# Start-up order of the node pass: SP load order, and where VectorE builds the split per-type tables relative to the first node step

A Trainium2 kernel in raw Bass, reviewed for correctness before it was run.

## The reference

~~~python
import numpy as np
import jax
import jax.numpy as jnp
def _softmax(x, axis=-1):
    return jax.nn.softmax(x, axis=axis)
def _gelu(x):
    return jax.nn.gelu(x, approximate=True)
def _silu(x):
    return jax.nn.silu(x)
def _sigmoid(x):
    return jax.nn.sigmoid(x)
def _layernorm(x, axis=-1, eps=1e-05):
    m = jnp.mean(x, axis=axis, keepdims=True)
    v = jnp.var(x, axis=axis, keepdims=True)
    return (x - m) / jnp.sqrt(v + eps)
def _scatter_add(tgt, idx, src, axis=0):
    return tgt.at[idx].add(src)
def _segment_sum(src, seg, n):
    return jax.ops.segment_sum(src, seg, n)
kernel_name = 'mk_gnn_preln_d1_gnn_r64_8986c4'
def setup_inputs(seed: int=0):
    np.random.seed(seed)
    _w = jnp.asarray
    def _rec_inputs():
        import jax
        import jax.numpy as jnp
        _gk = jax.random.key(seed)
        x = -8.776e-05 + 1 * jax.random.normal(jax.random.fold_in(_gk, 1), (50000, 128), jnp.float32)
        src = jax.random.randint(jax.random.fold_in(_gk, 2), (25000,), 0, 50000, jnp.int32)
        dst = jax.random.randint(jax.random.fold_in(_gk, 3), (25000,), 0, 50000, jnp.int32)
        _o = jnp.argsort(dst, stable=True)
        src = src[_o]
        dst = dst[_o]
        edge_type_4 = jax.random.randint(jax.random.fold_in(_gk, 12), (25000,), 0, 4, jnp.int32)
        node_type_3 = jax.random.randint(jax.random.fold_in(_gk, 13), (50000,), 0, 3, jnp.int32)
        return (x, src, dst, edge_type_4, node_type_3)
    x, src, dst, edge_type_4, node_type_3 = _rec_inputs()
    def _L0_gnn_setup():
        import jax, jax.numpy as jnp
        import numpy as np
        import math
        N, E, D, T, R, H = (625, 10000, 128, 3, 4, 8)
        DK = D // H
        def _hgt_forward(node_inp, node_type, edge_index, edge_type, Wk, bk, Wq, bq, Wv, bv, Wa, ba, rel_pri, rel_att, rel_msg, skip, ln_g, ln_b):
            n = node_inp.shape[0]
            out_dim = Wk.shape[2]
            n_heads, d_k = (rel_att.shape[1], rel_att.shape[2])
            sqrt_dk = math.sqrt(d_k)
            rng = jnp.arange(n)
            def type_proj(W, b):
                all_t = jnp.einsum('ni,tio->tno', node_inp, W) + b[:, None, :]
                return all_t[node_type, rng]
            k = type_proj(Wk, bk)
            q = type_proj(Wq, bq)
            v = type_proj(Wv, bv)
            src, dst = (edge_index[0], edge_index[1])
            q_e = q[dst].reshape(-1, n_heads, d_k)
            k_e = k[src].reshape(-1, n_heads, d_k)
            v_e = v[src].reshape(-1, n_heads, d_k)
            k_rot = jnp.zeros_like(k_e)
            msg = jnp.zeros_like(v_e)
            n_rel = rel_att.shape[0]
            for r in range(n_rel):
                m = (edge_type == r)[:, None, None]
                k_rot = k_rot + jnp.where(m, jnp.einsum('ehd,hdf->ehf', k_e, rel_att[r]), 0.0)
                msg = msg + jnp.where(m, jnp.einsum('ehd,hdf->ehf', v_e, rel_msg[r]), 0.0)
            att = (q_e * k_rot).sum(-1) * rel_pri[edge_type] / sqrt_dk
            seg_max = jax.ops.segment_max(att, dst, num_segments=n)
            seg_max = jnp.where(jnp.isfinite(seg_max), seg_max, 0.0)
            ex = jnp.exp(att - seg_max[dst])
            denom = jax.ops.segment_sum(ex, dst, num_segments=n)[dst] + 1e-16
            alpha = ex / denom
            out_e = (msg * alpha[:, :, None]).reshape(-1, out_dim)
            aggr = jax.ops.segment_sum(out_e, dst, num_segments=n)
            h = jax.nn.gelu(aggr, approximate=False)
            trans_all = jnp.einsum('no,top->tnp', h, Wa) + ba[:, None, :]
            trans = trans_all[node_type, rng]
            a = jax.nn.sigmoid(skip)[node_type][:, None]
            res = trans * a + node_inp * (1.0 - a)
            mu = res.mean(-1, keepdims=True)
            var = ((res - mu) ** 2).mean(-1, keepdims=True)
            normed = (res - mu) * jax.lax.rsqrt(var + 1e-05)
            return normed * ln_g[node_type] + ln_b[node_type]
        key = jax.random.key(seed)
        ks = jax.random.split(key, 16)
        glorot = lambda k, shape, fan: jax.random.normal(k, shape, jnp.float32) * math.sqrt(2.0 / fan)
        inp = {'node_inp': jax.random.normal(ks[0], (N, D), jnp.float32), 'node_type': jax.random.randint(ks[1], (N,), 0, T), 'edge_index': jax.random.randint(ks[2], (2, E), 0, N), 'edge_type': jax.random.randint(ks[3], (E,), 0, R), 'Wk': glorot(ks[4], (T, D, D), 2 * D), 'bk': jnp.zeros((T, D), jnp.float32), 'Wq': glorot(ks[5], (T, D, D), 2 * D), 'bq': jnp.zeros((T, D), jnp.float32), 'Wv': glorot(ks[6], (T, D, D), 2 * D), 'bv': jnp.zeros((T, D), jnp.float32), 'Wa': glorot(ks[7], (T, D, D), 2 * D), 'ba': jnp.zeros((T, D), jnp.float32), 'rel_pri': jnp.ones((R, H), jnp.float32), 'rel_att': glorot(ks[8], (R, H, DK, DK), 2 * DK), 'rel_msg': glorot(ks[9], (R, H, DK, DK), 2 * DK), 'skip': jnp.ones((T,), jnp.float32), 'ln_g': jnp.ones((T, D), jnp.float32), 'ln_b': jnp.zeros((T, D), jnp.float32)}
        return inp
    _L0_gnn_all = _L0_gnn_setup()
    _L0_gnn_in = {k: v for k, v in _L0_gnn_all.items() if k in ('Wk', 'bk', 'Wq', 'bq', 'Wv', 'bv', 'Wa', 'ba', 'rel_pri', 'rel_att', 'rel_msg', 'skip', 'ln_g', 'ln_b')}
    del _L0_gnn_all
    return {'x': x, 'src': src, 'dst': dst, 'edge_type_4': edge_type_4, 'node_type_3': node_type_3, 'L0_gnn_Wk': _L0_gnn_in['Wk'], 'L0_gnn_bk': _L0_gnn_in['bk'], 'L0_gnn_Wq': _L0_gnn_in['Wq'], 'L0_gnn_bq': _L0_gnn_in['bq'], 'L0_gnn_Wv': _L0_gnn_in['Wv'], 'L0_gnn_bv': _L0_gnn_in['bv'], 'L0_gnn_Wa': _L0_gnn_in['Wa'], 'L0_gnn_ba': _L0_gnn_in['ba'], 'L0_gnn_rel_pri': _L0_gnn_in['rel_pri'], 'L0_gnn_rel_att': _L0_gnn_in['rel_att'], 'L0_gnn_rel_msg': _L0_gnn_in['rel_msg'], 'L0_gnn_skip': _L0_gnn_in['skip'], 'L0_gnn_ln_g': _L0_gnn_in['ln_g'], 'L0_gnn_ln_b': _L0_gnn_in['ln_b']}
def reference(x, src, dst, edge_type_4, node_type_3, L0_gnn_Wk, L0_gnn_bk, L0_gnn_Wq, L0_gnn_bq, L0_gnn_Wv, L0_gnn_bv, L0_gnn_Wa, L0_gnn_ba, L0_gnn_rel_pri, L0_gnn_rel_att, L0_gnn_rel_msg, L0_gnn_skip, L0_gnn_ln_g, L0_gnn_ln_b):
    import jax
    import jax.numpy as jnp
    def _L0_gnn_ref(node_inp, node_type, edge_index, edge_type, Wk, bk, Wq, bq, Wv, bv, Wa, ba, rel_pri, rel_att, rel_msg, skip, ln_g, ln_b):
        import jax, jax.numpy as jnp
        import numpy as np
        import math
        N, E, D, T, R, H = (625, 10000, 128, 3, 4, 8)
        DK = D // H
        def _hgt_forward(node_inp, node_type, edge_index, edge_type, Wk, bk, Wq, bq, Wv, bv, Wa, ba, rel_pri, rel_att, rel_msg, skip, ln_g, ln_b):
            n = node_inp.shape[0]
            out_dim = Wk.shape[2]
            n_heads, d_k = (rel_att.shape[1], rel_att.shape[2])
            sqrt_dk = math.sqrt(d_k)
            rng = jnp.arange(n)
            def type_proj(W, b):
                all_t = jnp.einsum('ni,tio->tno', node_inp, W) + b[:, None, :]
                return all_t[node_type, rng]
            k = type_proj(Wk, bk)
            q = type_proj(Wq, bq)
            v = type_proj(Wv, bv)
            src, dst = (edge_index[0], edge_index[1])
            q_e = q[dst].reshape(-1, n_heads, d_k)
            k_e = k[src].reshape(-1, n_heads, d_k)
            v_e = v[src].reshape(-1, n_heads, d_k)
            k_rot = jnp.zeros_like(k_e)
            msg = jnp.zeros_like(v_e)
            n_rel = rel_att.shape[0]
            for r in range(n_rel):
                m = (edge_type == r)[:, None, None]
                k_rot = k_rot + jnp.where(m, jnp.einsum('ehd,hdf->ehf', k_e, rel_att[r]), 0.0)
                msg = msg + jnp.where(m, jnp.einsum('ehd,hdf->ehf', v_e, rel_msg[r]), 0.0)
            att = (q_e * k_rot).sum(-1) * rel_pri[edge_type] / sqrt_dk
            seg_max = jax.ops.segment_max(att, dst, num_segments=n)
            seg_max = jnp.where(jnp.isfinite(seg_max), seg_max, 0.0)
            ex = jnp.exp(att - seg_max[dst])
            denom = jax.ops.segment_sum(ex, dst, num_segments=n)[dst] + 1e-16
            alpha = ex / denom
            out_e = (msg * alpha[:, :, None]).reshape(-1, out_dim)
            aggr = jax.ops.segment_sum(out_e, dst, num_segments=n)
            h = jax.nn.gelu(aggr, approximate=False)
            trans_all = jnp.einsum('no,top->tnp', h, Wa) + ba[:, None, :]
            trans = trans_all[node_type, rng]
            a = jax.nn.sigmoid(skip)[node_type][:, None]
            res = trans * a + node_inp * (1.0 - a)
            mu = res.mean(-1, keepdims=True)
            var = ((res - mu) ** 2).mean(-1, keepdims=True)
            normed = (res - mu) * jax.lax.rsqrt(var + 1e-05)
            return normed * ln_g[node_type] + ln_b[node_type]
        return _hgt_forward(node_inp, node_type, edge_index, edge_type, Wk, bk, Wq, bq, Wv, bv, Wa, ba, rel_pri, rel_att, rel_msg, skip, ln_g, ln_b)
    edge_index = jnp.stack([src, dst])
    h = jnp.maximum(_layernorm(x, axis=-1), 0.0)
    x = x + _L0_gnn_ref(h, node_type_3, edge_index, edge_type_4, L0_gnn_Wk, L0_gnn_bk, L0_gnn_Wq, L0_gnn_bq, L0_gnn_Wv, L0_gnn_bv, L0_gnn_Wa, L0_gnn_ba, L0_gnn_rel_pri, L0_gnn_rel_att, L0_gnn_rel_msg, L0_gnn_skip, L0_gnn_ln_g, L0_gnn_ln_b)
    return x
_drawn_inputs = setup_inputs
def setup_inputs(seed=0):
    import zlib
    import numpy as np
    out = dict(_drawn_inputs(seed))
    spreads = {'L0_gnn_bk': (0.0, 0.8),
     'L0_gnn_bq': (0.0, 0.8),
     'L0_gnn_bv': (0.0, 0.1),
     'L0_gnn_ba': (0.0, 0.1),
     'L0_gnn_rel_pri': (1.0, 0.6),
     'L0_gnn_skip': (1.0, 0.2),
     'L0_gnn_ln_g': (1.0, 0.2),
     'L0_gnn_ln_b': (0.0, 0.1)}
    factors = {}
    for name, (base, spread) in spreads.items():
        noise = np.random.default_rng([zlib.crc32(name.encode()), seed]).standard_normal(out[name].shape)
        drawn = base * np.exp(spread * noise) if base else spread * noise
        out[name] = jnp.asarray(drawn.astype(out[name].dtype))
    for name, factor in factors.items():
        out[name] = (out[name] * factor).astype(out[name].dtype)
    return out
~~~

## The kernel before

This version passed the check below.

Parts that the change does not touch are left out, as marked.

~~~python
import math
import concourse.bass as bass
from concourse import mybir
from contextlib import ExitStack
F32 = mybir.dt.float32
BF16 = mybir.dt.bfloat16
I32 = mybir.dt.int32
ALU = mybir.AluOpType
ACT = mybir.ActivationFunctionType
P = 128
G = 4
W = P * G
LN_EPS = 1e-05
DEN_EPS = 1e-16
FAR = 1e30
EXP_LN_SET = 6
SKIP_ROW = 1 << 16
PARTS = 3
class Step:
    def __init__(self, first, ring, trip=0):
        self.first, self.ring, self.trip = first, ring, trip
        self.c = first + ring * trip
        self.slot = first % ring
        self.round = first // ring + trip
    def back(self, k):
        return Step(self.first - k, self.ring, self.trip)
def gnn_layer(nc, x, src, dst, etype, ntype, Wk, bk, Wq, bq, Wv, bv, Wa, ba,
              rel_pri, rel_att, rel_msg, skip, ln_g, ln_b, table, out):
    N, D = x.shape
    E = src.shape[0]
    T = Wk.shape[0]
    R, H, DK, _ = rel_att.shape
    ROW = table.shape[1]
    TAB = PARTS * T
    assert D == P and H * DK == D
    X0 = 8
    XC = slice(X0, X0 + D)
    C_RSTD, C_BIAS, C_RSTD_KEEP, C_BIAS_KEEP = range(X0 + D, X0 + D + 4)
    assert TAB <= 2 * X0 and C_BIAS_KEEP < ROW
    NG = 2 * G
    TURN = NG * TAB
    NW = P * NG
    NB = -(-N // NW)
    NC = -(-E // W)
    NT = NC * G
    E_LAST = E - (NC - 1) * W
    LO = min(NT, P)
    HI = NT - LO
    FULL = E // P
    REST = E - FULL * P
    RING = 4
    ctx = ExitStack()
    with ctx:
        def sb(name, shape, dt=F32):
            return ctx.enter_context(nc.sbuf_tensor(name, shape, dt))
        sems = {}
        def sem(name):
            if name not in sems:
                sems[name] = ctx.enter_context(nc.semaphore(name))
# ... lines 60 to 68 left out
        NTAB = 6
        tab = sb("tab", [TAB, NTAB, D])
        tab16 = sb("tab16", [TAB, NTAB, D], BF16)
        part_mask = sb("part_mask", [TAB, PARTS])
        type_of_row = sb("type_of_row", [TAB, P])
        spread_type = sb("spread_type", [TAB, P], BF16)
        gate_row = sb("gate_row", [TAB, 3])
        gate = sb("gate", [P, 4, T])
        minus_half = sb("minus_half", [P, NG])
# ... lines 78 to 101 left out
        hd_keep = carve(1)
        rows = sb("rows", [P, RING * NG * ROW])
        assert (NB - 1) % RING == 0
        rows16 = rows[:].bitcast(BF16)
        xa = rows[:].rearrange("p (s g d) -> p s g d", s=RING, g=NG)
        xa16 = rows16.rearrange("p (s g d) -> p s g d", s=RING, g=NG)
        xs = rows[:, NG * ROW:(NG + 2 * G) * ROW].rearrange("p (s g d) -> p s g d", s=2, g=G)
        xd = rows[:, (NG + 2 * G) * ROW:].rearrange("p (s g d) -> p s g d", s=RING, g=G)
        xs16 = rows16[:, 2 * NG * ROW:2 * (NG + 2 * G) * ROW].rearrange("p (s g d) -> p s g d", s=2, g=G)
        xd16 = rows16[:, 2 * (NG + 2 * G) * ROW:].rearrange("p (s g d) -> p s g d", s=RING, g=G)
        done_rows = sb("done_rows", [P, 2 * NG * D])
        oa = done_rows[:].rearrange("p (s g d) -> p s g d", s=2, g=NG)
        oe = done_rows[:].rearrange("p (s g d) -> p s g d", s=RING, g=G)
        tab_r1, tab_r2 = (done_rows[0:TAB, k * NTAB * D:(k + 1) * NTAB * D].rearrange("p (n d) -> p n d", n=NTAB)
                          for k in range(2))
        nt_all = sb("nt_all", [P, NB * NG], I32)
# ... lines 118 to 124 left out
        hc = sb("hc", [P, 2, NG, D])
        hot_t = sb("hot_t", [TAB, RING, 2, W], BF16)
        nm = sb("nm", [P, NG, D])
        rows_f = nm[:].rearrange("p g d -> p (g d)")[:, 0:6 * P].rearrange("p (a k e) -> p a k e", a=2, k=3)
        tab_hi, tab_mid = (hc[0:TAB, k].rearrange("p g d -> p (g d)")[:, 0:NTAB * D // 2].bitcast(BF16)
                           .rearrange("p (n d) -> p n d", n=NTAB) for k in range(2))
        tab_lo = nm[0:TAB].rearrange("p g d -> p (g d)")[:, 0:NTAB * D // 2].bitcast(BF16)\
            .rearrange("p (n d) -> p n d", n=NTAB)
        icur = sb("icur", [P, 2, 2, G], I32)
        scur = sb("scur", [P, RING, G], I32)
        hs = sb("hs", [P, G, D])
        hd = sb("hd", [P, G, D])
        tyb_s = sb("tyb_s", [P, W], BF16)
        tyb_d = sb("tyb_d", [P, RING, W], BF16)
        etb = sb("etb", [P, 2, W], I32)
        dstb = sb("dstb", [P, 2, W + 1], I32)
        step = sb("step", [P, W], I32)
        cut = sb("cut", [P, 2, W])
        top = sb("top", [P, W + 1])
        run = sb("run", [P, 2, W])
        yge2 = sb("yge2", [P, 2, W])
        psum = [ctx.enter_context(nc.psum_tensor(f"bank{i}", [P, W], F32)) for i in range(8)]
        RES_BANKS = ((psum[0], psum[1]), (psum[4], psum[5]))
        block = ctx.enter_context(nc.Block())
        def after(eng, name, value):
            if not isinstance(value, int) or value > 0:
                eng.wait_ge(sem(name), value)
        def hold(eng, name):
            eng.sem_inc(sem(name), 1)
        W_LOADS = 16 * (4 + 2 + H)
        HEAD = 2 * RING
        def steps(eng, body, n, depth):
            trips = (n - 2 - HEAD) // RING
            for j in range(HEAD):
                body(Step(j, RING))
            with eng.Fori(0, trips) as i:
                for u in range(RING):
                    body(Step(HEAD + u, RING, i))
            for j in range(HEAD + trips * RING, n + depth):
                body(Step(j, RING))
        def node_steps(eng, body):
            steps(eng, body, NB, 2)
        def edge_steps(eng, body):
            steps(eng, body, NC, 3)
        def live(s, k, n):
            return not isinstance(s.c, int) or 0 <= s.c - k < n
        def flat(t):
            return t.rearrange("p g d -> p (g d)")
        TAB_A, TAB_G, TAB_B, TAB_K, TAB_V, TAB_Q = range(NTAB)
        @block.sync
        def _(sp):
            def load_x(base, s):
                sp.dma_start(xa[:, s.slot, :, XC], x[bass.ds(base, NW), :].rearrange("(p j) d -> p j d", j=NG))\
                    .then_inc(sem(f"x_in{s.slot}"), 16)
            sp.dma_start(nt_all[:, (NB - 1) * NG:], ntype[N - NW:N].rearrange("(p j) -> p j", j=NG))\
                .then_inc(sem("types_in"), 16)
            sp.dma_start(nt_all[:, 0:(NB - 1) * NG].rearrange("p (b j) -> p b j", j=NG),
                         ntype[0:(NB - 1) * NW].rearrange("(b p j) -> p b j", p=P, j=NG)).then_inc(sem("types_in"), 16)
            ahead = 2
            for b in range(ahead):
                load_x(b * NW, Step(b, RING))
            sp.dma_start(gate[:, 0, :], skip.rearrange("(a t) -> a t", a=1).to_broadcast([P, T]))\
                .then_inc(sem("gates_in"), 16)
            for part in range(PARTS):
                sp.dma_start(gate_row[part * T:(part + 1) * T, 0:1], skip.rearrange("(t a) -> t a", a=1))\
                    .then_inc(sem("gates_in"), 16)
            for part in range(PARTS):
                for k, v in enumerate((ba, ln_g, ln_b, bk, bv, bq)):
                    sp.dma_start(tab[part * T:(part + 1) * T, k, :], v).then_inc(sem("tab_in"), 16)
            sp.wait_ge(sem("cleared"), 1)
            for k, (v, shift) in enumerate(((src, 0), (dst, 0), (dst, 1))):
                sp.dma_start(rows_i[0:LO, 0, k, :],
                             v[shift:shift + LO * P].rearrange("(t e) -> t e", e=P)).then_inc(sem("index_in"), 16)
                n = FULL - LO if REST or not shift else FULL - LO - 1
                sp.dma_start(rows_i[0:n, 1, k, :],
                             v[shift + LO * P:shift + (LO + n) * P].rearrange("(t e) -> t e", e=P))\
                    .then_inc(sem("index_in"), 16)
                tail = v[shift + (LO + n) * P:E]
                sp.dma_start(rows_i[n:n + 1, 1, k, 0:tail.shape[0]],
                             tail.rearrange("(t e) -> t e", t=1)).then_inc(sem("index_in"), 16)
            w = sem("weights_in")
            for dst_w, src_w in ((wk, Wk), (wq, Wq), (wv, Wv), (wa, Wa)):
                sp.dma_start(dst_w[:, :, :], src_w.rearrange("t i o -> i t o")).then_inc(w, 16)
            for dst_w, src_w in ((att_c, rel_att), (msg_c, rel_msg)):
                sp.dma_start(dst_w[:, :, :], src_w.rearrange("r h d f -> (h d) r f")).then_inc(w, 16)
            for h in range(H):
                sp.dma_start(pri[h * DK:(h + 1) * DK, :],
                             rel_pri[:, h:h + 1].rearrange("r a -> a r").to_broadcast([DK, R]),
                             allow_slow_non_contiguous=True).then_inc(w, 16)
            def store(name, rows_out, sbuf, base, slot):
                sp.dma_start(rows_out[bass.ds(base, NW), :].rearrange("(p j) d -> p j d", j=NG), sbuf)\
                    .then_inc(sem(f"{name}{slot}"), 16)
            def node_body(s):
                if live(s, 0, NB):
                    after(sp, "n_sc1", s.c + 1)
                    after(sp, "n_type", s.c + 1)
                    last = isinstance(s.c, int) and s.c == NB - 1
                    if last:
                        q = s.back(1)
                        sp.wait_ge(sem(f"t_out{q.slot}"), 16 * (q.round + 1))
                    store("t_out", table, xa[:, s.slot], N - NW if last else s.c * NW, s.slot)
                if live(s, -ahead, NB):
                    f = s.back(-ahead)
                    after(sp, "n_xb", 2 * (f.c - RING + 1))
                    after(sp, f"t_out{f.slot}", 16 * f.round)
                    load_x(min(f.c * NW, N - NW) if isinstance(f.c, int) else f.c * NW, f)
                if isinstance(s.c, int) and s.c == NB:
                    for slot in range(RING):
                        sp.wait_ge(sem(f"t_out{slot}"), 16 * len(range(slot, NB, RING)))
                    sp.sem_inc(sem("table_stored"), 1)
                if live(s, 2, NB):
                    p = s.back(2)
                    after(sp, "n_out", 2 * (p.c + 1))
                    last = isinstance(p.c, int) and p.c == NB - 1
                    if last:
                        q = p.back(1)
                        sp.wait_ge(sem(f"o_out{q.slot % 2}"), 16 * len(range(q.slot % 2, q.c + 1, 2)))
                    store("o_out", out, oa[:, p.slot % 2], N - NW if last else p.c * NW, p.slot % 2)
            node_steps(sp, node_body)
            for slot in range(2):
# ... lines 245 to 264 left out
        def _(pool):
# ... lines 266 to 272 left out
            pool.memset(head_ones[:], 1.0).then_inc(sem("pool_prep"), 1)
            pool.memset(part_mask[:], 1.0).then_inc(sem("pool_prep"), 1)
            pool.wait_ge(sem("pool_prep"), 4)
            for t in (ident, ident16):
# ... lines 277 to 279 left out
            pool.affine_select(out=ho, in_=ho, compare_op=ALU.is_ge, fill=0.0, base=0,
                               pattern=[[-DK, H], [0, DK]], channel_multiplier=1).then_inc(sem("pool_prep"), 1)
            pool.affine_select(out=part_mask[:], in_=part_mask[:], compare_op=ALU.is_ge, fill=0.0, base=0,
                               pattern=[[-T, PARTS]], channel_multiplier=1).then_inc(sem("pool_prep"), 1)
            pool.wait_ge(sem("pool_prep"), 6)
            pool.affine_select(out=part_mask[:], in_=part_mask[:], compare_op=ALU.is_ge, fill=0.0, base=T - 1,
                               pattern=[[T, PARTS]], channel_multiplier=-1).then_inc(sem("const"), 1)
            pool.affine_select(out=ho, in_=ho, compare_op=ALU.is_ge, fill=0.0, base=DK - 1,
                               pattern=[[DK, H], [0, DK]], channel_multiplier=-1).then_inc(sem("const"), 1)
            pool.iota(type_of_row[:], pattern=[[0, P]], base=0, channel_multiplier=1,
                      allow_small_or_imprecise_dtypes=True).then_inc(sem("const"), 1)
            def linker(name, base):
                k = [0]
                def link(ins):
                    k[0] += 1
                    ins.then_inc(sem(name), 1)
                    after(pool, name, base + k[0])
                    hold(pool, "pool_turns")
                return link
            def norm1(s):
                col = lambda c: xa[:, s.slot, :, c]
                keep = keep_n[:, bass.ds(s.c * NG, NG)]
                link = linker("pool_n1", 4 * s.c)
                link(pool.tensor_scalar(sc1[:, 0], mv1[:, :, 1], LN_EPS, None, ALU.add))
                link(pool.tensor_tensor(col(C_RSTD), sc1[:, 0], minus_half[:], ALU.pow))
                pool.tensor_tensor(col(C_RSTD_KEEP), col(C_RSTD), keep, ALU.mult)
                link(pool.tensor_tensor(sc1[:, 1], mv1[:, :, 0], col(C_RSTD), ALU.mult))
                link(pool.tensor_scalar(col(C_BIAS), sc1[:, 1], -1.0, None, ALU.mult))
                pool.tensor_tensor(col(C_BIAS_KEEP), col(C_BIAS), keep, ALU.mult).then_inc(sem("n_sc1"), 1)
            def norm2(s, n, mv, sc, link, done):
                link(pool.tensor_scalar(sc[:, 0, 0:n], mv[:, 0:n, 1], LN_EPS, None, ALU.add))
                link(pool.tensor_tensor(sc[:, 1, 0:n], sc[:, 0, 0:n], minus_half[:, 0:n], ALU.pow))
                link(pool.tensor_tensor(sc[:, 2, 0:n], mv[:, 0:n, 0], sc[:, 1, 0:n], ALU.mult))
                pool.tensor_scalar(sc[:, 3, 0:n], sc[:, 2, 0:n], -1.0, None, ALU.mult).then_inc(sem(done), 1)
            pool.wait_ge(sem("keep_ready"), 1)
            def node_body(s):
# ... lines 316 to 326 left out
            def gathers(s, k):
                for g in range(G):
                    pool.indirect_dma_start(
                        out=xd[:, s.slot, g, :] if k else xs[:, s.slot % 2, g, :], out_offset=None, in_=table,
                        in_offset=bass.IndirectOffsetOnAxis(ap=icur[:, s.slot % 2, k, g:g + 1], axis=0))\
                        .then_inc(sem(f"g_{'sd'[k]}{s.slot}"), 16)
# ... lines 333 to 344 left out
            pool.wait_ge(sem("n_xb"), 2 * (NB - 1))
            gather_indices(Step(0, RING))
            gathers(Step(0, RING), 0)
            gathers(Step(0, RING), 1)
            def edge_body(s):
                n = s.back(-1)
                if live(s, 2, NC):
                    a = s.back(2)
                    after(pool, "e_top", a.c + 1)
                    hold(pool, "pool_turns")
                    pool.tensor_tensor(from_left, top[:, 0:W], cut[:, a.slot % 2], ALU.add).then_inc(sem("e_left"), 1)
                if live(s, 3, NC):
                    p = s.back(3)
# ... lines 358 to 360 left out
                if live(s, 1, NC):
# ... lines 362 to 365 left out
                    pool.tensor_tensor(step[:], dstb[:, b.slot % 2, 1:W + 1], dstb[:, b.slot % 2, 0:W],
                                       ALU.subtract).then_inc(sem("e_step"), 1)
                if live(s, -1, NC):
                    gather_indices(n)
# ... lines 370 to 372 left out
                if live(s, 3, NC):
# ... lines 374 to 376 left out
                    pool.tensor_tensor(oe[:, p.slot], xd[:, p.slot, :, XC],
                                       yge2[:, p.slot % 2].rearrange("p (g d) -> p g d", g=G), ALU.add)\
                        .then_inc(sem("e_out"), 1)
                    pool.tensor_copy(scur[:, p.slot], index[:, p.c, 2, :] if isinstance(p.c, int) else
# ... lines 381 to 387 left out
                if live(s, 3, NC):
                    if isinstance(p.c, int) and p.c == 0:
                        pool.wait_ge(sem("nodes_stored"), 1)
                    for g in range(G):
                        pool.indirect_dma_start(
                            out=out, out_offset=bass.IndirectOffsetOnAxis(ap=scur[:, p.slot, g:g + 1], axis=0),
                            in_=oe[:, p.slot, g, :], in_offset=None, bounds_check=N - 1, oob_is_err=False)\
                            .then_inc(sem(f"scattered{p.slot}"), 16)
            edge_steps(pool, edge_body)
            for slot in range(RING):
                pool.wait_ge(sem(f"scattered{slot}"), 16 * G * len(range(slot, NC, RING)))
        @block.scalar
        def _(act):
            act.wait_ge(sem("gates_in"), 16 * (1 + PARTS))
            act.activation(gate[:, 1, :], gate[:, 0, :], ACT.Exp, scale=-1.0).then_inc(sem("gate_exp"), 1)
            act.activation(gate_row[:, 1:2], gate_row[:, 0:1], ACT.Exp, scale=-1.0).then_inc(sem("gate_exp"), 1)
            def keep_hot(s):
                after(act, "n_hot_ps", s.c + 1)
                act.activation(hot_t[:, s.slot], psum[3][0:TAB, :].bitcast(BF16).rearrange("p (k e) -> p k e", k=2),
                               ACT.Copy).then_inc(sem("n_hot"), 1)
            def node_body(s):
# ... lines 409 to 421 left out
                if live(s, 1, NB):
# ... lines 423 to 430 left out
                    ins.then_inc(sem("n_nm"), 1)
            keep_hot(Step(0, RING))
            node_steps(act, node_body)
            def edge_body(s):
# ... lines 435 to 486 left out
        def _(pe):
            pe.wait_ge(sem("const"), 7)
            pe.wait_ge(sem("tables_ready"), 1)
            pe.wait_ge(sem("hot_n_ready"), 1)
            def by_type(ps, hot, tab_row, start, stop):
                for g in range(G):
                    ins = pe.matmul(ps[:, g * P:(g + 1) * P], hot[:, g * P:(g + 1) * P], tab16[:, tab_row, :],
                                    start=start, stop=stop, skip_group_check=True)
                return ins
# ... lines 496 to 503 left out
            def node_body(s):
                if live(s, 1, NB):
# ... lines 506 to 508 left out
                    for h, res in enumerate(RES_BANKS[p.slot % 2]):
                        after(pe, "n_hc", 2 * p.c + h + 1)
                        pe.matmul(res[:], ident[:], flat(hc[:, p.slot % 2, h * G:(h + 1) * G]),
                                  start=True, stop=False, skip_group_check=True)
                        by_type(res, hot_t[:, p.slot, h], TAB_A, False, True).then_inc(sem("n_res"), 1)
                if live(s, 2, NB):
                    p = s.back(2)
# ... lines 516 to 525 left out
                if live(s, -1, NB):
                    if live(s, 2, NB):
                        after(pe, "n_y", 2 * p.c + 2)
                    turn_hot(s.back(-1))
            turn_hot(Step(0, RING))
            pe.wait_ge(sem("rows_ready"), 1)
            for k in range(3):
# ... lines 533 to 539 left out
            def project(ps, weights, tab_row, rows_m, hot, s):
                for t in range(T):
                    pe.matmul(ps[:], weights[:, t], rows_m[:, t], start=(t == 0), stop=False)
                return pe.matmul(ps[:], tab16[:, tab_row, :], hot, start=False, stop=True)
            def edge_body(s):
                c, b, a, z = s, s.back(1), s.back(2), s.back(3)
# ... lines 546 to 575 left out
                if live(s, 0, NC):
                    after(pe, "e_hot", c.c + 1)
                    pe.matmul(psum[2][:], spread_type[:], hot_t[:, c.slot, 0], start=True, stop=True)\
                        .then_inc(sem("e_spread"), 1)
                    after(pe, "e_qs", c.c)
                    pe.matmul(psum[5][:], spread_type[:], hot_t[:, c.slot, 1], start=True, stop=True)\
                        .then_inc(sem("e_spread"), 1)
                if live(s, 1, NC):
# ... lines 584 to 590 left out
                    ins.then_inc(sem("e_msg"), 1)
                    after(pe, "e_prod", b.c + 1)
                    after(pe, "e_tyb", 2 * (min(b.c + 2, NC) if isinstance(b.c, int) else b.c + 2))
                    pe.matmul(psum[5][:], head_ones[:], prod, start=True, stop=True).then_inc(sem("e_att"), 1)
                if live(s, 2, NC):
                    after(pe, "e_y2", a.c)
                    after(pe, "e_gm", a.c + 1)
                    for g in range(G):
                        cols = slice(g * P, (g + 1) * P)
                        for t in range(T):
                            pe.matmul(psum[6][:, cols], gm[:, t, cols], wa[:, t], start=(t == 0), stop=False)
                        ins = pe.matmul(psum[6][:, cols], hot_t[:, a.slot, 1, cols], tab16[:, TAB_A, :],
                                        start=False, stop=True)
                    ins.then_inc(sem("e_res"), 1)
            edge_steps(pe, edge_body)
        @block.vector
        def _(dve):
            chain = [0]
            def link(ins):
                chain[0] += 1
                ins.then_inc(sem("dve_prep"), 1)
                dve.wait_ge(sem("dve_prep"), chain[0])
            dve.memset(top[:, W:W + 1], 0.0)
            dve.memset(run[:, :, W - 1:W], 0.0)
            dve.memset(hot_flat[:, NB * NG * TAB:], 0.0)
            dve.memset(dstb[:, 0, 0:1], -1).then_inc(sem("dve_init"), 1)
            def one_hot(hot, types, n):
                v = hot.rearrange("p n (k t) -> p n k t", k=PARTS)
                for t in range(T):
                    ins = dve.tensor_scalar(v[:, :, :, t], types.unsqueeze(2).to_broadcast([P, n, PARTS]),
                                            float(t), None, ALU.is_equal)
                return ins
            dve.wait_ge(sem("types_in"), 32)
            one_hot(hot_n, nt_all[:], NB * NG).then_inc(sem("hot_n_ready"), 1)
            dve.wait_ge(sem("gate_exp"), 2)
            link(dve.tensor_scalar(gate[:, 1, :], gate[:, 1, :], 1.0, None, ALU.add))
            link(dve.reciprocal(gate[:, 2, :], gate[:, 1, :]))
            link(dve.tensor_scalar(gate[:, 3, :], gate[:, 2, :], -1.0, 1.0, ALU.mult, ALU.add))
            link(dve.tensor_scalar(gate_row[:, 1:2], gate_row[:, 1:2], 1.0, None, ALU.add))
            link(dve.reciprocal(gate_row[:, 2:3], gate_row[:, 1:2]))
            dve.wait_ge(sem("hot_n_ready"), 1)
            link(dve.tensor_scalar(keep_n[:], hot_n[:, :, 0], gate[:, 3, 0:1], None, ALU.mult))
            link(dve.scalar_tensor_tensor(keep_n[:], hot_n[:, :, 1], gate[:, 3, 1:2], keep_n[:], ALU.mult, ALU.add))
            dve.scalar_tensor_tensor(keep_n[:], hot_n[:, :, 2], gate[:, 3, 2:3], keep_n[:], ALU.mult, ALU.add)\
                .then_inc(sem("keep_ready"), 1)
            dve.wait_ge(sem("tab_in"), 16 * PARTS * NTAB)
            link(dve.tensor_scalar(tab[:, TAB_A, :], tab[:, TAB_A, :], gate_row[:, 2:3], None, ALU.mult))
            link(dve.tensor_copy(tab_hi, tab[:]))
            link(dve.tensor_tensor(tab_r1, tab[:], tab_hi, ALU.subtract))
            link(dve.tensor_copy(tab_mid, tab_r1))
            link(dve.tensor_tensor(tab_r2, tab_r1, tab_mid, ALU.subtract))
            link(dve.tensor_copy(tab_lo, tab_r2))
            dve.wait_ge(sem("const"), 7)
            link(dve.tensor_scalar(tab16[:], tab_hi, part_mask[:, 0:1], None, ALU.mult))
            for part, t in ((1, tab_mid), (2, tab_lo)):
                link(dve.scalar_tensor_tensor(tab16[:], t, part_mask[:, part:part + 1], tab16[:],
                                              ALU.mult, ALU.add))
            dve.scalar_tensor_tensor(spread_type[:], type_of_row[:], float(T - 1), type_of_row[:],
                                     ALU.is_le, ALU.mult).then_inc(sem("tables_ready"), 1)
            def prepare_edges():
                dve.wait_ge(sem("index_in"), 16 * 9)
                dve.tensor_copy(rows_f, rows_i[:]).then_inc(sem("rows_ready"), 1)
                dve.wait_ge(sem("cols_ps"), 3)
                for k in range(3):
                    last = dve.tensor_copy(cols_f[:, k, :], psum[k][:, 0:NT])
                link(last)
                for k in range(2):
                    dve.tensor_scalar(index[:, :, k, :], cols_f[:, k, :].rearrange("p (c g) -> p c g", g=G),
                                      0.0, None, ALU.max).then_inc(sem("index_ready"), 1)
                link(dve.tensor_tensor(last_of_run[:], cols_f[:, 1, :], cols_f[:, 2, :], ALU.is_equal))
                dve.scalar_tensor_tensor(index[:, :, 2, :], last_of_run[:].rearrange("p (c g) -> p c g", g=G),
                                         float(SKIP_ROW), cols_f[:, 1, :].rearrange("p (c g) -> p c g", g=G),
                                         ALU.mult, ALU.add).then_inc(sem("index_ready"), 1)
                dve.wait_ge(sem("weights_in"), W_LOADS)
                link(dve.tensor_scalar(pri[:], pri[:], 1.0 / math.sqrt(DK), None, ALU.mult))
                per_head = lambda t: t.rearrange("p (h f) -> p h f", h=H)
                for r in range(R):
                    for to, from_, scale in ((att_w, att_c, pri[:, r:r + 1]), (msg_w, msg_c, 1.0)):
                        dve.scalar_tensor_tensor(per_head(to[:, r]),
                                                 from_[:, r].unsqueeze(1).to_broadcast([P, H, DK]), scale,
                                                 per_head(head_ones[:]), ALU.mult, ALU.mult)
                for t in range(T):
                    ins = dve.tensor_scalar(wa[:, t], wa[:, t], gate[:, 2, t:t + 1], None, ALU.mult)
                ins.then_inc(sem("weights_ready"), 1)
            def stats(rows_of, n, b, mv, name, count, ready=None):
                for g in range(n):
                    if ready:
                        ready(g)
                    ins = dve.bn_stats(b[:, g], rows_of(g))
                ins.then_inc(sem(name + "_parts"), 1)
                after(dve, name + "_parts", count + 1)
                hold(dve, "dve_turns")
                for g in range(n):
                    ins = dve.bn_aggr(mv[:, g], b[:, g])
                ins.then_inc(sem(name), 1)
            def node_body(s):
                if live(s, 0, NB):
                    after(dve, f"x_in{s.slot}", 16 * (s.round + 1))
                    after(dve, "n_sc1", s.c)
                    dve.tensor_copy(xa16[:, s.slot, :, 0:TAB], hot_n[:, bass.ds(s.c * NG, NG), :]).then_inc(sem("n_type"), 1)
                    stats(lambda g: xa[:, s.slot, g, XC], NG, bst, mv1, "n_mv1", s.c)
                    if isinstance(s.c, int) and s.c == 0:
                        prepare_edges()
                if live(s, 1, NB):
                    p = s.back(1)
                    after(dve, "n_sc2", p.c)
                    res = RES_BANKS[p.slot % 2]
                    stats(lambda g: res[g // G][:, g % G * P:(g % G + 1) * P], NG, bst2, mv2, "n_mv2", p.c,
                          lambda g: after(dve, "n_res", 2 * p.c + g // G + 1) if g % G == 0 else None)
                if live(s, 2, NB):
                    p = s.back(2)
                    after(dve, "n_nm", p.c + 1)
                    halves = [flat(nm[:, h * G:(h + 1) * G]) for h in range(2)]
                    for h in range(2):
                        after(dve, "n_g", 2 * p.c + h + 1)
                        dve.tensor_tensor(halves[h], halves[h], psum[2 + h][:], ALU.mult).then_inc(sem("n_y"), 1)
                    after(dve, f"o_out{p.slot % 2}", 16 * (2 * p.round + p.slot // 2))
                    for h, bank in enumerate((6, 7)):
                        after(dve, "n_y", 2 * p.c + h + 1)
                        after(dve, "n_xb", 2 * p.c + h + 1)
                        dve.tensor_tensor(flat(oa[:, p.slot % 2, h * G:(h + 1) * G]), halves[h], psum[bank][:],
                                          ALU.add).then_inc(sem("n_out"), 1)
            node_steps(dve, node_body)
            def mask(out_ap, types, value, rows_in):
                return dve.scalar_tensor_tensor(out_ap, types, float(value), rows_in, ALU.is_equal, ALU.mult)
            def edge_body(s):
                c, b, a, z = s, s.back(1), s.back(2), s.back(3)
                if live(s, 1, NC):
                    after(dve, "e_turned", b.c + 1)
                    after(dve, "e_tyb", 2 * (b.c + 1))
                    after(dve, "e_q", b.c)
                    for t in range(T):
                        ins = mask(hdm[:, t], tyb_d[:, b.slot], t, psum[1][:])
                    ins.then_inc(sem("e_hdm"), 1)
                if live(s, 2, NC):
                    dve.tensor_copy(top[:, 0:1], top[:, W:W + 1])
                    after(dve, "e_cut", a.c + 1)
                    after(dve, "e_att", a.c + 1)
                    at = a.slot % 2
                    dve.tensor_tensor_scan(top[:, 1:W + 1], cut[:, at], psum[5][:], top[:, W:W + 1],
                                           ALU.add, ALU.max).then_inc(sem("e_top"), 1)
                    after(dve, "e_top", a.c + 1)
                    dve.tensor_tensor(te[:, 1], psum[5][:], top[:, 1:W + 1], ALU.subtract).then_inc(sem("e_te1"), 1)
                if live(s, 3, NC):
                    after(dve, "e_res", z.c + 1)
                    after(dve, "e_hc", z.c + 1)
                    dve.tensor_tensor(hd_keep, hd_keep, psum[6][:], ALU.add).then_inc(sem("e_sum"), 1)
                if live(s, 2, NC):
                    after(dve, "e_left", a.c + 1)
                    dve.tensor_tensor(te[:, 0], from_left, top[:, 1:W + 1], ALU.subtract).then_inc(sem("e_te"), 1)
                if live(s, 3, NC):
                    after(dve, "e_sum", z.c + 1)
# ... lines 743 to 749 left out
                if live(s, 2, NC):
                    after(dve, "e_ce", a.c + 1)
                    after(dve, "e_msg", a.c + 1)
                    dve.tensor_tensor(pm, psum[4][:], ce[:, 1], ALU.mult).then_inc(sem("e_pm"), 1)
                    dve.tensor_tensor_scan(run[:, 1], ce[:, 0], ce[:, 1], run[:, 1, W - 1:W],
                                           ALU.mult, ALU.add).then_inc(sem("e_wsum"), 1)
                    after(dve, "e_pm", a.c + 1)
                    dve.tensor_tensor_scan(run[:, 0], ce[:, 0], pm, run[:, 0, W - 1:W],
                                           ALU.mult, ALU.add).then_inc(sem("e_run"), 1)
                if live(s, 3, NC):
                    after(dve, "e_nm", z.c + 1)
                    after(dve, "e_g", z.c + 1)
                    dve.tensor_tensor(yge, nme, psum[7][:], ALU.mult).then_inc(sem("e_y"), 1)
                    after(dve, "e_y", z.c + 1)
                    after(dve, "e_b", z.c + 1)
                    after(dve, "e_out", z.c - 1)
                    dve.tensor_tensor(yge2[:, z.slot % 2], yge, psum[6][:], ALU.add).then_inc(sem("e_y2"), 1)
                if live(s, 2, NC):
                    after(dve, "e_inv0", a.c + 1)
                    after(dve, "e_wsum", a.c + 1)
                    dve.scalar_tensor_tensor(nt1, run[:, 1], DEN_EPS, inv0, ALU.add, ALU.mult)\
                        .then_inc(sem("e_nt"), 1)
                    after(dve, "e_nt", 2 * a.c + 1)
                    dve.scalar_tensor_tensor(nt2, nt1, 2.0, inv0, ALU.subtract, ALU.mult).then_inc(sem("e_nt"), 1)
                    after(dve, "e_nt", 2 * a.c + 2)
                    after(dve, "e_run", a.c + 1)
                    dve.scalar_tensor_tensor(ag, nt2, -1.0, run[:, 0], ALU.mult, ALU.mult)\
                        .then_inc(sem("e_ag"), 1)
                if live(s, 1, NC):
# ... lines 779 to 783 left out
                    after(dve, "e_qs", b.c + 1)
                    dve.tensor_tensor(prod, psum[3][:], qs, ALU.mult).then_inc(sem("e_prod"), 1)
                if live(s, 2, NC):
                    after(dve, "e_ge", a.c + 1)
# ... lines 788 to 798 left out
TABLE_ROW = 144
_INS = ["x", "src", "dst", "edge_type_4", "node_type_3"] + [
    "L0_gnn_" + n for n in ("Wk", "bk", "Wq", "bq", "Wv", "bv", "Wa", "ba", "rel_pri", "rel_att",
                            "rel_msg", "skip", "ln_g", "ln_b")]
def kernel(**inputs):
# ... lines 804 to 808 left out
    for name in _INS:
        a = np.ascontiguousarray(inputs[name])
        arrays["in_" + name] = a
        args.append(nc.dram_tensor("in_" + name, a.shape, mybir.dt.from_np(a.dtype), kind="ExternalInput").ap())
    shape = inputs["x"].shape
    args.append(nc.dram_tensor("out_x", shape, F32, kind="ExternalOutput").ap())
    table = nc.dram_tensor("node_table", (shape[0], TABLE_ROW), F32, kind="Internal").ap()
# ... lines 816 to 819 left out
~~~

## The change

The start of the kernel is rearranged so that the first layer-norm statistics need not wait for the eighteen small table loads and the chain that splits the tables into three bf16 parts. VectorE now computes the statistics of node step 0 first, then builds `tab16` and `spread_type` in `prepare_tables()`, then runs `prepare_edges()`. On the SP queue only the first block of `x` stays ahead of the gate and table loads; the second block follows them. GpSimd can then work on the first normalisation while VectorE prepares the tables.

~~~diff
--- before.py
+++ after.py
@@ -180,18 +180,19 @@
                 .then_inc(sem("types_in"), 16)
             sp.dma_start(nt_all[:, 0:(NB - 1) * NG].rearrange("p (b j) -> p b j", j=NG),
                          ntype[0:(NB - 1) * NW].rearrange("(b p j) -> p b j", p=P, j=NG)).then_inc(sem("types_in"), 16)
             ahead = 2
-            for b in range(ahead):
-                load_x(b * NW, Step(b, RING))
+            load_x(0, Step(0, RING))
             sp.dma_start(gate[:, 0, :], skip.rearrange("(a t) -> a t", a=1).to_broadcast([P, T]))\
                 .then_inc(sem("gates_in"), 16)
             for part in range(PARTS):
                 sp.dma_start(gate_row[part * T:(part + 1) * T, 0:1], skip.rearrange("(t a) -> t a", a=1))\
                     .then_inc(sem("gates_in"), 16)
             for part in range(PARTS):
                 for k, v in enumerate((ba, ln_g, ln_b, bk, bv, bq)):
                     sp.dma_start(tab[part * T:(part + 1) * T, k, :], v).then_inc(sem("tab_in"), 16)
+            for b in range(1, ahead):
+                load_x(b * NW, Step(b, RING))
             sp.wait_ge(sem("cleared"), 1)
             for k, (v, shift) in enumerate(((src, 0), (dst, 0), (dst, 1))):
                 sp.dma_start(rows_i[0:LO, 0, k, :],
                              v[shift:shift + LO * P].rearrange("(t e) -> t e", e=P)).then_inc(sem("index_in"), 16)
@@ -632,22 +633,23 @@
             link(dve.tensor_scalar(keep_n[:], hot_n[:, :, 0], gate[:, 3, 0:1], None, ALU.mult))
             link(dve.scalar_tensor_tensor(keep_n[:], hot_n[:, :, 1], gate[:, 3, 1:2], keep_n[:], ALU.mult, ALU.add))
             dve.scalar_tensor_tensor(keep_n[:], hot_n[:, :, 2], gate[:, 3, 2:3], keep_n[:], ALU.mult, ALU.add)\
                 .then_inc(sem("keep_ready"), 1)
-            dve.wait_ge(sem("tab_in"), 16 * PARTS * NTAB)
-            link(dve.tensor_scalar(tab[:, TAB_A, :], tab[:, TAB_A, :], gate_row[:, 2:3], None, ALU.mult))
-            link(dve.tensor_copy(tab_hi, tab[:]))
-            link(dve.tensor_tensor(tab_r1, tab[:], tab_hi, ALU.subtract))
-            link(dve.tensor_copy(tab_mid, tab_r1))
-            link(dve.tensor_tensor(tab_r2, tab_r1, tab_mid, ALU.subtract))
-            link(dve.tensor_copy(tab_lo, tab_r2))
             dve.wait_ge(sem("const"), 7)
-            link(dve.tensor_scalar(tab16[:], tab_hi, part_mask[:, 0:1], None, ALU.mult))
-            for part, t in ((1, tab_mid), (2, tab_lo)):
-                link(dve.scalar_tensor_tensor(tab16[:], t, part_mask[:, part:part + 1], tab16[:],
-                                              ALU.mult, ALU.add))
-            dve.scalar_tensor_tensor(spread_type[:], type_of_row[:], float(T - 1), type_of_row[:],
-                                     ALU.is_le, ALU.mult).then_inc(sem("tables_ready"), 1)
+            def prepare_tables():
+                dve.wait_ge(sem("tab_in"), 16 * PARTS * NTAB)
+                link(dve.tensor_scalar(tab[:, TAB_A, :], tab[:, TAB_A, :], gate_row[:, 2:3], None, ALU.mult))
+                link(dve.tensor_copy(tab_hi, tab[:]))
+                link(dve.tensor_tensor(tab_r1, tab[:], tab_hi, ALU.subtract))
+                link(dve.tensor_copy(tab_mid, tab_r1))
+                link(dve.tensor_tensor(tab_r2, tab_r1, tab_mid, ALU.subtract))
+                link(dve.tensor_copy(tab_lo, tab_r2))
+                link(dve.tensor_scalar(tab16[:], tab_hi, part_mask[:, 0:1], None, ALU.mult))
+                for part, t in ((1, tab_mid), (2, tab_lo)):
+                    link(dve.scalar_tensor_tensor(tab16[:], t, part_mask[:, part:part + 1], tab16[:],
+                                                  ALU.mult, ALU.add))
+                dve.scalar_tensor_tensor(spread_type[:], type_of_row[:], float(T - 1), type_of_row[:],
+                                         ALU.is_le, ALU.mult).then_inc(sem("tables_ready"), 1)
             def prepare_edges():
                 dve.wait_ge(sem("index_in"), 16 * 9)
                 dve.tensor_copy(rows_f, rows_i[:]).then_inc(sem("rows_ready"), 1)
                 dve.wait_ge(sem("cols_ps"), 3)
@@ -689,8 +691,9 @@
                     after(dve, "n_sc1", s.c)
                     dve.tensor_copy(xa16[:, s.slot, :, 0:TAB], hot_n[:, bass.ds(s.c * NG, NG), :]).then_inc(sem("n_type"), 1)
                     stats(lambda g: xa[:, s.slot, g, XC], NG, bst, mv1, "n_mv1", s.c)
                     if isinstance(s.c, int) and s.c == 0:
+                        prepare_tables()
                         prepare_edges()
                 if live(s, 1, NB):
                     p = s.back(1)
                     after(dve, "n_sc2", p.c)
~~~

## The check

The check is the build for the chip, then a run in the instruction-level simulator with its race detector on. The run must end, and the outputs must be finite and agree with the reference within bounds. The ways it can end:

A. it passes
B. a data race: two accesses to the same memory (SBUF, PSUM or DRAM) that nothing orders, a PSUM bank conflict among them
C. a semaphore race: a wait that different increments can meet, or an increment or clear that is not ordered with a wait and can change what the wait sees
D. deadlock or hang: instructions wait on each other for ever, whether the build finds the cycle, the simulator stops, or the run times out
E. NaN or inf turns up in an output or on the way
F. wrong values: finite, but they differ from the reference by more than the check allows
G. a read of memory that was never written or still holds another tile's data, or an access out of bounds
H. the build refuses the kernel: no space, an operand or instruction that the hardware rules do not allow, or a check of the builder such as low-precision accumulation
I. the chip stops the program with an error

## The review, before the run

The main risk is scratch memory. `prepare_tables` uses views of node-pass buffers: `tab_hi` and `tab_mid` lie in `hc`, `tab_lo` in `nm`, and `tab_r1` and `tab_r2` in `done_rows`. Before the change, all of this ended before VectorE raised `n_mv1`. Now `n_mv1` reaches 1 first, so GpSimd's `norm1(0)`, SP's first table store and the load of block 2 may run beside it.

**`hc`, the place that deserves the least trust.** The node body that fills `hc` is not shown. The `n_hc` waits and the engine roles point to ScalarE, gated by `n_sc1`, which no longer implies that the tables are finished. Another path closes this:
- ScalarE calls `keep_hot(Step(0, RING))` before `node_steps(act, node_body)`, and that waits for `n_hot_ps` >= 1.
- PE raises it in `turn_hot(Step(0, RING))`, which comes after `pe.wait_ge(sem("tables_ready"), 1)`.
- `tables_ready` is raised by the `spread_type` instruction, after a `link` has waited for the last read of `tab_lo` and every earlier table operation.

So no ScalarE node step can touch `hc` while it holds `tab_hi` or `tab_mid`.

**`nm`.** `rows_f` overwrites `tab_lo` in `prepare_edges`, but the last `tab_lo` read is linked first. ScalarE writes `nm` for block 0 only in its step 1. That follows statistics VectorE makes after `prepare_edges`, where `cols_ps` has covered PE's reads of `rows_f`.

**`done_rows`.** `oa` is first written by VectorE in step 2, after the linked table chain. The first `o_out` store waits for `n_out`.

**GpSimd and SP beside the tables.** The shown `norm1` touches `sc1`, `mv1`, `keep_n`, `minus_half` and columns of `xa` slot 0. SP stores slot 0 and loads slot 2 of `rows`. None of these is a table view. `rows_i` was already loaded with no order against the table chain in the passing version, so it should not overlap that chain's buffers.

**Same-engine order.** The Trainium skill's VectorE page says that the drain alone does not make a read after a write safe. Each dependent table step is still wrapped in `link`. `gate_row[:, 2:3]` was linked earlier, and `part_mask` and `type_of_row` are covered by `dve.wait_ge(sem("const"), 7)`, which now stands earlier.

**Counts.**
- `tab_in` is 3 × 6 DMAs × 16 = 288, equal to `16 * PARTS * NTAB`.
- `chain[0]` grows in emission order, and each increment is followed by its own wait, so moving the calls keeps `dve_prep` exact.
- NB = 49. Step 0 is in the unrolled head of 8, where `s.c` is an integer, so `prepare_tables` is emitted once. Inside `Fori`, `s.c` is not an integer.
- `x_in1` still gets one 16-count for block 1, waited for in step 1. Blocks 2 and 3 use other slots.

**Deadlock.** VectorE step 0 waits for `x_in0` (SP's third DMA), for `n_sc1` >= 0 (no wait is emitted) and for its own `n_mv1_parts`. It needs nothing from PE before `tables_ready`. GpSimd's visible `const` increments precede its `keep_ready` wait. PE then gets `tables_ready`, does `turn_hot(0)` and waits for `rows_ready`. VectorE raises that in `prepare_edges` before waiting for `cols_ps`. There is no cycle. SP waits only for `cleared` before its index and weight loads.

**First use of the tables.** PE reads `tab16` and `spread_type` only behind its `tables_ready` wait.

**Scoping and numerics.** `part` and `t` become locals of `prepare_tables`, and no visible later code uses the outer ones. Arithmetic, shapes and dtypes are the same.

What remains is a hidden alias, such as `bst` or `sc1` sharing memory with a table view, or a hidden early writer of `hc`.

Chances: A 91%, B 5%, C 0.5%, D 1.5%, E 0.5%, F 0.5%, G 0.5%, H 0.4%, I 0.1%.

Forecast: A.

## The result

The version passed the check.

## An earlier try

An earlier version of this change failed with a data race:

~~~text
RaceCondition: Single-core race (core 0)
WRITE(rows) without proper synchronization with prior op WRITE(rows) which is Pool instruction #6, but this WRITE is only synchronized with Pool instructions through #4.
Prior Instruction I-462 :  PL Memset out=[dt.float32@rows_set:[[4608, 128], [144, 32], [1, 8]]] mode=Const constant=0 
Current Instruction I-6121 : DVE TensorCopy wait:S[x_in0]>=16 out=[dt.bfloat16@rows_set:[[9216, 128], [288, 8], [1, 9]]] in=[dt.bfloat16@arena_set:[[35840, 128], [1, 72]]]  update:S[n_type]++1
~~~

From that version to this one:

~~~diff
--- before.py
+++ after.py
@@ -628,27 +628,27 @@
             link(dve.reciprocal(gate[:, 2, :], gate[:, 1, :]))
             link(dve.tensor_scalar(gate[:, 3, :], gate[:, 2, :], -1.0, 1.0, ALU.mult, ALU.add))
             link(dve.tensor_scalar(gate_row[:, 1:2], gate_row[:, 1:2], 1.0, None, ALU.add))
             link(dve.reciprocal(gate_row[:, 2:3], gate_row[:, 1:2]))
             dve.wait_ge(sem("hot_n_ready"), 1)
             link(dve.tensor_scalar(keep_n[:], hot_n[:, :, 0], gate[:, 3, 0:1], None, ALU.mult))
             link(dve.scalar_tensor_tensor(keep_n[:], hot_n[:, :, 1], gate[:, 3, 1:2], keep_n[:], ALU.mult, ALU.add))
             dve.scalar_tensor_tensor(keep_n[:], hot_n[:, :, 2], gate[:, 3, 2:3], keep_n[:], ALU.mult, ALU.add)\
                 .then_inc(sem("keep_ready"), 1)
+            dve.wait_ge(sem("const"), 7)
             def prepare_tables():
                 dve.wait_ge(sem("tab_in"), 16 * PARTS * NTAB)
                 link(dve.tensor_scalar(tab[:, TAB_A, :], tab[:, TAB_A, :], gate_row[:, 2:3], None, ALU.mult))
                 link(dve.tensor_copy(tab_hi, tab[:]))
                 link(dve.tensor_tensor(tab_r1, tab[:], tab_hi, ALU.subtract))
                 link(dve.tensor_copy(tab_mid, tab_r1))
                 link(dve.tensor_tensor(tab_r2, tab_r1, tab_mid, ALU.subtract))
                 link(dve.tensor_copy(tab_lo, tab_r2))
-                dve.wait_ge(sem("const"), 7)
                 link(dve.tensor_scalar(tab16[:], tab_hi, part_mask[:, 0:1], None, ALU.mult))
                 for part, t in ((1, tab_mid), (2, tab_lo)):
                     link(dve.scalar_tensor_tensor(tab16[:], t, part_mask[:, part:part + 1], tab16[:],
                                                   ALU.mult, ALU.add))
                 dve.scalar_tensor_tensor(spread_type[:], type_of_row[:], float(T - 1), type_of_row[:],
                                          ALU.is_le, ALU.mult).then_inc(sem("tables_ready"), 1)
             def prepare_edges():
                 dve.wait_ge(sem("index_in"), 16 * 9)
                 dve.tensor_copy(rows_f, rows_i[:]).then_inc(sem("rows_ready"), 1)
~~~

## Which parts matter

Each of these was run through the same check:

- the change without its part at lines 184 to 185 (from `for b in range(ahead):`) of the kernel before: failed with a data race ("RaceCondition: Single-core race (core 0) / WRITE(rows) without proper synchronization with prior op WRITE(rows) that updates x_in1 to 16, but this WRITE only waited on x_in1 >= 0. Both are SDMA packets (numbered per (queue, engine) ring, over the whole run, in the order their producers registered them): prior is packets on HWDGE queue of SP (qSPDynamicHW) engines 0,1,2,3,4,5,6,7,8,9,10,11,12,13,14,15 (#3 on engine 0); current is packets on HWDGE queue of SP (qSPDynamicHW) engines 0,1,2,3,4,5,6,7,8,9,10,11,12,13,14,15 (#26 on engine 0): same ring (engine ")
- the change without its part at lines 194 to 194 (from `sp.wait_ge(sem("cleared"), 1)`) of the kernel before: deadlocked ("DeadlockException: Deadlock detected! / simulate(): machine quiescent with 40 timeline(s) still parked — deadlock: /   core 0 I-106: parked on SemWait { wait: SyncWait { sync_type: semaphore, id: 107, ant_name: Some("n_sc1"), wait_mode: sem_ge_imm, wait_value: Some(2), wait_reg: None }, receive_overhead_ns: 0 }")

## Why

The version passes. The printed runs settle three places, and the rest is read from the code.

**The type columns of `rows`, decided by the earlier try.** VectorE's step 0 writes `dve.tensor_copy(xa16[:, s.slot, :, 0:TAB], ...)`. The race report shows that a GpSimd memset writes the first 8 fp32 columns of all 32 rows of `rows` (`[[4608, 128], [144, 32], [1, 8]]`). The copy writes 9 bf16 values in 8 of those rows, which is 4.5 words inside the cleared 8.

In the version before the change, `dve.wait_ge(sem("const"), 7)` stood in straight-line code ahead of `node_steps(dve, node_body)`. It therefore covered this copy as well as the reads of `part_mask` and `type_of_row`. The earlier try carried the wait into `prepare_tables()`, which runs after step 0's copy and statistics. The copy's own wait was then only the one for `x_in0`, the earlier waits ordered it only behind Pool instructions through #4, and it was reported as a race with the memset, Pool instruction #6.

The passing version differs in one line: the wait stands before `prepare_tables` is defined, and so before the node steps. Which of the seven `const` increments covers the memset cannot be read from the printed lines.

**Block 1 of `x` is loaded exactly once.** The change takes block 1 out of the first loop and adds it after the `tab` loads.
- Without the first part, block 1 is loaded twice. On engine 0 the SP loads count from zero as two type loads (#0, #1), block 0 (#2), block 1 (#3), one gate load (#4), three `gate_row` loads (#5 to #7), eighteen `tab` loads (#8 to #25) and block 1 again (#26). This takes one packet per load on that engine. The report names #3 and #26. Both use one ring, yet the write that "only waited on x_in1 >= 0" is a race. The Trainium skill's page "DMA: Bandwidth & Descriptors" also says that a shared queue does not order writes.
- Without the second part, block 1 is never loaded. At the head of its step 1, VectorE waits for `x_in1` >= 16, ahead of the statistics for that block. The next load into slot 1 is block 5, which SP issues in step 3. SP's step 1 comes before that and waits for `n_sc1` >= 2, which GpSimd can give only after block 1's statistics. The report shows a timeline parked on exactly that value, though it does not name the engine.

**Table scratch in `hc`, `nm` and `done_rows`.** Step 0 now raises `n_mv1` before the tables are built, so GpSimd's `norm1` and SP's first table store may overlap the table chain.
- `hc` is protected, provided that ScalarE fills it and `turn_hot` raises `n_hot_ps` (both on lines left out), because ScalarE calls `keep_hot(Step(0, RING))` before its node steps. That waits for `n_hot_ps`, and PE calls `turn_hot(Step(0, RING))` only after `pe.wait_ge(sem("tables_ready"), 1)`.
- `tab_lo` in `nm` is read before `rows_f` overwrites it, because the last step that reads `tab_lo` is wrapped in `link`.
- `oa` in `done_rows` is first written by VectorE in step 2, later on the same engine and after linked steps.

A `tables_ready` raised before the last read of `tab_mid`, or a `keep_hot` moved behind the node steps, could take away the order on `hc`. Neither was run.

**Counts.** `tab_in` receives 3 × 6 × 16 = 288, the value waited for. `dve_prep` stays exact because `chain[0]` grows in emission order. `prepare_tables` is emitted once, for the integer step 0.

**Not settled.** No run puts the table build back ahead of step 0 while keeping the new load order. The evidence does not show whether the reordering saves time. The aliases in the left-out arena are covered only by the pass itself.

## On a chip

No run on a chip is shown, so neither correctness there nor any gain in start-up time is established. The code keeps a semaphore wait behind each dependent table step, and the Trainium skill's page "VectorE: DVE Perf Modes" says that the drain alone does not make a same-engine read after a write safe on silicon and names a semaphore among the measured cures.

## The review in hindsight

The forecast was right. On the scratch buffers, the deciding step was the `hc` path: `keep_hot(Step(0, RING))` waits on `turn_hot`, which stands behind `tables_ready`. On the loads, "`x_in1` still gets one 16-count for block 1" is the count that both left-out runs depend on.

There is one real gap. The review says "`part_mask` and `type_of_row` are covered by `dve.wait_ge(sem("const"), 7)`, which now stands earlier", and stops there. It gives the wait only the duty of guarding the table operands, which would hold equally well inside `prepare_tables`. It does not ask why the wait was kept ahead of step 0, and that placement is what separates this version from the racing one.

The memset is on lines left out, so it could not be quoted. There were visible hints, though: SP stores whole rows with `xa[:, s.slot]`, and the step-0 copy fills only 9 bf16 values of the 8 fp32 columns before `XC`. Together they suggest an earlier writer of those columns, against which step 0's copy needs an order.

## What to carry to other kernels

When a block of set-up code moves to a later place, list everything that came after each of its waits in the old order, not only the operands the block reads. A wait may also order a later write against an initial memset, as `const` did here, so it may have to stay behind when the block moves. When a prefetch loop is split in two, count that each block is loaded exactly once: loading it twice gave a race even on one DMA ring, and not loading it at all gave a deadlock.
